# A change to a kernel

A Trainium2 kernel in raw Bass. Each change is traced through the code before it is run; then its result is given, and at the end why.

## The inputs

From the reference program:

~~~python
kernel_name = 'mk_lm_tower_d1_tok_ids256_r4_1782e4'
~~~

The reference program's inputs, by name, type and shape:

~~~text
x: int32 [64, 200]
L0_tok_item_emb: float32 [50001, 64]
L0_tok_pos_emb: float32 [200, 64]
L0_tok_ln0_w: float32 [64]
L0_tok_ln0_b: float32 [64]
L0_tok_cw: float32 [2, 101, 64, 2]
L0_tok_fln_w: float32 [2, 64]
L0_tok_fln_b: float32 [2, 64]
L0_tok_d1_w: float32 [2, 64, 256]
L0_tok_d1_b: float32 [2, 256]
L0_tok_d2_w: float32 [2, 256, 64]
L0_tok_d2_b: float32 [2, 64]
L0_tok_iln_w: float32 [2, 64]
L0_tok_iln_b: float32 [2, 64]
L0_attn_Wq: float32 [64, 512]
L0_attn_Wk: float32 [64, 512]
L0_attn_Wv: float32 [64, 512]
L0_attn_Wo: float32 [512, 64]
L0_ffn_Wr: float32 [64, 8]
L0_ffn_br: float32 [8]
L0_ffn_ln_g: float32 [8, 64]
L0_ffn_ln_b: float32 [8, 64]
L0_ffn_W1: float32 [8, 64, 256]
L0_ffn_b1: float32 [8, 256]
L0_ffn_W2: float32 [8, 256, 64]
L0_ffn_b2: float32 [8, 64]
~~~

## The kernel

This version passes the check below. Parts that the changes do not touch are left out, as marked.

~~~python
from contextlib import ExitStack
import concourse.bass as bass
from concourse import mybir
F32 = mybir.dt.float32
F16 = mybir.dt.float16
I32 = mybir.dt.int32
ALU = mybir.AluOpType
ACT = mybir.ActivationFunctionType
AX_X = mybir.AxisListType.X
RMAX = bass.bass_isa.ReduceOp.max
BATCH = 64
SEQ = 200
HID = 64
DFF = 256
HEADS = 8
EXPERTS = 8
EDIM = 256
LAYERS = 2
P = 128
S = SEQ // 2
TILES = 2 * BATCH
GT = 8
GROUPS = TILES // GT
NC = GT // 2 * S
PT_ = 4
PAIRS = BATCH // 2
# ... lines 27 to 34 left out
ds = bass.ds
# ... lines 36 to 40 left out
def first(g):
    return isinstance(g, int) and g == 0
def pipelined(eng, count, unroll, stages):
    lag = max(k for _, k in stages)
    start = unroll
    while start < lag + 2:
        start += unroll
    start = min(start, count)
    rounds = (count - start) // unroll
    def one(step, phase):
        for stage, k in stages:
            if isinstance(step, int) and not 0 <= step - k < count:
                continue
            stage(step - k, (phase - k) % unroll)
    for step in range(start):
        one(step, step % unroll)
    if rounds:
        with eng.Fori(start // unroll, start // unroll + rounds) as i:
            for u in range(unroll):
                for stage, k in stages:
                    stage(i * unroll + (u - k), (u - k) % unroll)
    for step in range(start + rounds * unroll, count + lag):
        one(step, step % unroll)
def build(nc, x, emb, pos, ln0_w, ln0_b, cw, fln_w, fln_b, d1_w, d1_b, d2_w, d2_b, iln_w, iln_b,
          wq, wk, wv, wo, wr, br, ln_g, ln_b, w1, b1, w2, b2, dft_re, dft_im, eye, selector, iota8,
          kern_dram, turn_dram, out):
    ctx = ExitStack()
    names = {}
    def sem(name):
        if name not in names:
            names[name] = ctx.enter_context(nc.semaphore(name))
        return names[name]
    def sb(stack, name, shape, dt=F32):
        return stack.enter_context(nc.sbuf_tensor(name, shape, dt))
    def pb(stack, name, shape, dt=F32):
        return stack.enter_context(nc.psum_tensor(name, shape, dt))
    with ctx:
        X = sb(ctx, "X", [P, TILES, HID])
        EYE = sb(ctx, "EYE", [P, P])
        NHALF, PHALF = sb(ctx, "NHALF", [P, GT]), sb(ctx, "PHALF", [P, GT])
        EPS_T, EPS_L = sb(ctx, "EPS_T", [P, GT]), sb(ctx, "EPS_L", [P, GT])
# ... lines 82 to 86 left out
        FW = sb(ctx, "FW", [P, LAYERS])
# ... lines 88 to 93 left out
        W1S = sb(ctx, "W1S", [P, EXPERTS, EDIM], F16)
        WRS = sb(ctx, "WRS", [P, EXPERTS], F16)
        W2S = sb(ctx, "W2S", [P, EXPERTS, 2, HID])
        B1S = sb(ctx, "B1S", [P, EXPERTS, 2])
        B2S = sb(ctx, "B2S", [P, EXPERTS])
        BR = sb(ctx, "BR", [S, EXPERTS])
        SEL = sb(ctx, "SEL", [P, EXPERTS, HID], F16)
# ... lines 101 to 106 stand in the diff
            src = bass.AP(tensor=kern_dram.tensor, offset=(l * HID + g * CH) * LAGS, ap=[[1, S], [LAGS, CH], [1, SEQ]])
            sp.dma_start(T[g % NBUF][:], src).then_inc(sem(f"filter_loaded{g % NBUF}"), 16)
        with ExitStack() as st:
# ... lines 110 to 137 left out
            NT = 2 * GT
# ... lines 139 to 144 left out
            SUM, CEN, SQ = ([sb(st, f"n_{n}{i}", shape) for i in range(2)] for n, shape in
                            (("SUM", [P, NT]), ("CEN", [P, NT, HID]), ("SQ", [P, NT, HID])))
            SS, RS, RT = (sb(st, f"n_{n}", [P, NT]) for n in ("SS", "RS", "RT"))
            block = st.enter_context(nc.Block())
            @block.sync
            def _(sp):
# ... lines 151 to 221 left out
            def _(pool):
# ... lines 223 to 231 left out
            def _(act):
# ... lines 233 to 244 left out
                for g in range(NSTEPS):
                    act.wait_ge(sem("n_cen"), g + 1)
                    n = STEPS[g][1]
                    nc.scalar.activation(SQ[g % 2][:, 0:n], CEN[g % 2][:, 0:n], ACT.Square,
                                         scale=HID ** -0.5).then_inc(sem("n_sq"), 1)
            @block.tensor
            def _(pe):
# ... lines 252 to 273 left out
            def _(dve):
# ... lines 275 to 277 left out
                def centre(g, b):
                    t, n = STEPS[g]
                    for part in range(t // GT, -(-(t + n) // GT)):
                        dve.wait_ge(sem(f"gathered{part}"), 16 * min(GT, S - part * GT))
                    xg = X[:, t:t + n, :]
                    dve.wait_ge(sem("pos_filled"), g + 1)
                    nc.vector.tensor_tensor(xg, xg, POS[:, t:t + n, :], ALU.add).then_inc(sem("pos_added"), 1)
                    dve.wait_ge(sem("pos_added"), g + 1)
                    nc.vector.reduce_sum(SUM[b][:, 0:n], xg, AX_X).then_inc(sem("n_sum"), 1)
                    dve.wait_ge(sem("n_sum"), g + 1)
                    nc.vector.scalar_tensor_tensor(CEN[b][:, 0:n], SUM[b][:, 0:n].unsqueeze(2).broadcast_to([P, n, HID]),
                                                   -1.0 / HID, xg, ALU.mult, ALU.add).then_inc(sem("n_cen"), 1)
                def scale(g, b):
                    dve.wait_ge(sem("n_sq"), g + 1)
                    t, n = STEPS[g]
                    steps = [NEWTON * g]
                    def chain(ins):
                        ins.then_inc(sem("n_newton"), 1)
                        steps[0] += 1
                        dve.wait_ge(sem("n_newton"), steps[0])
                    v = nc.vector
                    ss, rs, rt = SS[:, 0:n], RS[:, 0:n], RT[:, 0:n]
                    chain(v.reduce_sum(ss, SQ[b][:, 0:n], AX_X))
                    chain(v.tensor_scalar(ss, ss, EPS_TOK, None, ALU.add))
                    chain(v.tensor_scalar(rs.bitcast(I32), ss.bitcast(I32), -0.5, float(0x5F3759DF), ALU.mult, ALU.add))
                    for _ in range(ROOTS):
                        chain(v.tensor_tensor(rt, rs, rs, ALU.mult))
                        chain(v.scalar_tensor_tensor(rt, rt, -0.5, ss, ALU.mult, ALU.mult))
                        chain(v.scalar_tensor_tensor(rs, rt, 1.5, rs, ALU.add, ALU.mult))
                    v.tensor_tensor(X[:, t:t + n, :], CEN[b][:, 0:n], rs.unsqueeze(2).broadcast_to([P, n, HID]),
                                    ALU.mult).then_inc(sem("n_norm"), 1)
# ... lines 309 to 321 left out
                def link(ins):
                    ins.then_inc(sem("prepared"), 1)
                    count[0] += 1
                    dve.wait_ge(sem("prepared"), count[0])
# ... lines 326 to 363 left out
        for l in range(LAYERS):
            with ExitStack() as lay:
                with ExitStack() as st:
# ... lines 367 to 370 left out
                    def _(sp):
# ... lines 372 to 375 left out
                    def _(pe):
# ... lines 377 to 391 left out
                    def _(dve):
# ... lines 393 to 400 left out
                with ExitStack() as st:
                    def two(name, shape, dt=F32):
                        return [sb(st, f"{name}{l}_{i}", shape, dt) for i in range(2)]
                    SUM, SS, RS = two("f_SUM", [S, 2, GT]), two("f_SS", [S, 2, GT]), two("f_RS", [S, 2, GT])
                    CEN, SQ = two("f_CEN", [S, 2, GT, HID]), two("f_SQ", [S, 2, GT, HID])
                    XN = two("f_XN", [S, GT, HID])
# ... lines 407 to 410 left out
                    PT = pb(st, f"f_PT{l}", [P, 512])
                    PH = [pb(st, f"f_PH{l}_{i}", [P, 512]) for i in range(4)]
# ... lines 413 to 418 left out
                    if not last_layer:
                        @block.sync
                        def _(sp):
# ... lines 422 to 424 left out
                    def _(dve):
                        def centre(k, src, g, b):
                            nc.vector.reduce_sum(SUM[b][:, k, :], src, AX_X).then_inc(sem(f"f_sum{k}"), 1)
                            dve.wait_ge(sem(f"f_sum{k}"), gb + g + 1)
                            nc.vector.scalar_tensor_tensor(
                                CEN[b][:, k], SUM[b][:, k, :].unsqueeze(2).broadcast_to([S, GT, HID]),
                                -1.0 / HID, src, ALU.mult, ALU.add).then_inc(sem(f"f_cen{k}"), 1)
                        def squares(k, g, b):
                            dve.wait_ge(sem(f"f_sq{k}"), gb + g + 1)
                            nc.vector.reduce_sum(SS[b][:, k, :], SQ[b][:, k], AX_X).then_inc(sem(f"f_ss{k}"), 1)
                        def scale_in(g, b):
# ... lines 436 to 438 left out
                            nc.vector.tensor_tensor(XN[b][:], CEN[b][:, 0],
                                                    RS[b][:, 0, :].unsqueeze(2).broadcast_to([S, GT, HID]),
                                                    ALU.mult).then_inc(sem("f_norm0"), 1)
                        def residual(g, b):
# ... lines 443 to 446 left out
                            nc.vector.scalar_tensor_tensor(R[b][:], PY[b][:, 0:NC], D2B[:, l:l + 1], XT[b][:], ALU.add,
                                                           ALU.add).then_inc(sem("f_r"), 1)
# ... lines 449 to 453 left out
                        def affine_out(g, b):
                            dve.wait_ge(sem("f_rs1"), gb + g + 1)
                            nc.vector.tensor_tensor(HB[b][:], CEN[b][:, 1], RS[b][:, 1, :].unsqueeze(2).broadcast_to([S, GT, HID]),
                                                    ALU.mult).then_inc(sem("f_norm1"), 1)
                            dve.wait_ge(sem("f_norm1"), gb + g + 1)
                            nc.vector.tensor_tensor(HB[b][:], HB[b][:], LASTW[:].unsqueeze(1).broadcast_to([S, GT, HID]),
                                                    ALU.mult).then_inc(sem("f_lastw"), 1)
# ... lines 461 to 468 left out
                    def _(act):
                        def square(k, g, b):
                            act.wait_ge(sem(f"f_cen{k}"), gb + g + 1)
                            nc.scalar.activation(SQ[b][:, k], CEN[b][:, k], ACT.Square, scale=HID ** -0.5).then_inc(sem(f"f_sq{k}"), 1)
                        def affine(g, b):
# ... lines 474 to 476 left out
                            nc.scalar.activation(XT[b][:], PT[:, 0:NC], ACT.Identity, bias=FB[:, l:l + 1],
                                                 scale=FW[:, l:l + 1]).then_inc(sem("f_xt_sb"), 1)
# ... lines 479 to 489 left out
                    def _(pool):
                        def rstd(k, g, b):
                            pool.wait_ge(sem(f"f_ss{k}"), gb + g + 1)
                            nc.gpsimd.tensor_tensor(RS[b][:, k, :], SS[b][:, k, :], EPS_T[0:S, :], ALU.add).then_inc(sem(f"f_var{k}"), 1)
                            pool.wait_ge(sem(f"f_var{k}"), gb + g + 1)
                            nc.gpsimd.tensor_tensor(RS[b][:, k, :], RS[b][:, k, :], NHALF[0:S, 0:GT],
                                                    ALU.pow).then_inc(sem(f"f_rs{k}"), 1)
                        def scale_out(g, b):
                            pool.wait_ge(sem("f_rs1"), gb + g + 1)
                            nc.gpsimd.tensor_tensor(X[0:S, ds(g * GT, GT), :], CEN[b][:, 1],
                                                    RS[b][:, 1, :].unsqueeze(2).broadcast_to([S, GT, HID]),
                                                    ALU.mult).then_inc(sem("f_norm1"), 1)
# ... lines 502 to 504 left out
                    def _(pe):
                        def transpose_in(g, b):
                            pe.wait_ge(sem("f_norm0"), gb + g + 1)
                            if not first(g):
                                pe.wait_ge(sem("f_xt_sb"), gb + g)
                            for p in range(GT // 2):
                                last = nc.tensor.transpose(PT[:, p * S:(p + 1) * S], XN[b][:, 2 * p:2 * p + 2, :],
                                                           EYE[0:S, 0:S])
                            last.then_inc(sem("f_xt"), 1)
# ... lines 514 to 530 left out
                        def transpose_out(g, b):
                            pe.wait_ge(sem("f_r"), gb + g + 1)
                            if not first(g):
                                pe.wait_ge(sem("f_cen1"), gb + g)
                            for p in range(GT // 2):
                                last = nc.tensor.transpose(PR[:, 2 * p:2 * p + 2, :], R[b][:, p * S:(p + 1) * S],
# ... lines 537 to 542 stand in the diff
            SUM, SS, RS = two("a_SUM", [S, PT_]), two("a_SS", [S, PT_]), two("a_RS", [S, PT_])
            CEN, SQ, XN = two("a_CEN", [S, PT_, HID]), two("a_SQ", [S, PT_, HID]), two("a_XN", [S, PT_, 2, HID])
            H2, L2 = two("a_H2", [P, NC], F16), two("a_L2", [P, NC], F16)
            U = two("a_U", [S, PT_, HEADS, HID])
            TS = two("a_TS", [P, 2, NC], F16)
            AT = two("a_AT", [S, 2, NC])
# ... lines 549 to 551 left out
            PU = pb(st, "a_PU", [P, 512])
            PT = PU
            fSUM, fSS, fRS = (sb(st, f"x_{n}", [S, 2, GT]) for n in ("SUM", "SS", "RS"))
            fCEN, fSQ = (sb(st, f"x_{n}", [S, 2, GT, HID]) for n in ("CEN", "SQ"))
            fXN, fHB = (sb(st, f"x_{n}", [S, GT, HID]) for n in ("XN", "HB"))
            fXT, fR = (sb(st, f"x_{n}", [P, NC]) for n in ("XT", "R"))
            fG = sb(st, "x_G", [P, 4, NC])
            PF = pb(st, "x_PF", [P, 512])
            PFR = PF[0:S, :].rearrange("s (t h) -> s t h", h=HID)
            L1 = LAYERS - 1
            PTT = pb(st, "a_PTT", [P, 512])
            PO = pb(st, "a_PO", [P, 512])
            PS = [pb(st, f"a_PS{i}", [P, 2, 512]) for i in range(2)]
# ... lines 565 to 570 stand in the diff
                begin()
                main(0)
                main(1)
                with eng.Fori(2, GROUPS - AHEAD) as g:
                    main(g)
                for g in range(GROUPS - AHEAD, GROUPS):
                    main(g)
            def fed(g):
                return not isinstance(g, int) or 0 <= g < GROUPS - AHEAD
            def along(step, g, k):
                if fed(g):
                    step(g, k)
                if fed(g - 1):
# ... lines 584 to 589 stand in the diff
                    nc.vector.scalar_tensor_tensor(CEN[b][:], SUM[b][:].unsqueeze(2).broadcast_to([S, PT_, HID]),
                                                   -1.0 / HID, tiles_of(p), ALU.mult, ALU.add).then_inc(sem("a_cen"), 1)
                def squares(p, b):
                    dve.wait_ge(sem("a_sq"), p + 1)
                    nc.vector.reduce_sum(SS[b][:], SQ[b][:], AX_X).then_inc(sem("a_ss"), 1)
                def scale(p, b):
                    dve.wait_ge(sem("a_rs"), p + 1)
                    if late(p):
                        dve.wait_ge(sem("a_xt"), p - 1)
                    nc.vector.tensor_tensor(XN[b][:], CEN[b][:].unsqueeze(2).broadcast_to([S, PT_, 2, HID]),
                                            RS[b][:].unsqueeze(2).unsqueeze(3).broadcast_to([S, PT_, 2, HID]),
                                            ALU.mult).then_inc(sem("a_norm"), 1)
                def low(p, b):
                    dve.wait_ge(sem("a_h2"), 2 * p + 2)
                    nc.vector.tensor_tensor(L2[b][:], PT[:, 0:NC], H2[b][:], ALU.subtract).then_inc(sem("a_l2"), 1)
# ... lines 605 to 608 left out
                def query_low(n, h):
# ... lines 610 to 612 left out
                    nc.vector.tensor_tensor(ts[other, h % 2, :], PTT[own, 0:NC], ts[own, h % 2, :],
                                            ALU.subtract).then_inc(sem("a_tlow"), 1)
                def feed_forward(g, k):
# ... lines 616 to 619 left out
                    if k in (1, 15):
# ... lines 621 to 624 left out
                        v.reduce_sum(fSUM[:, i, :], src, AX_X).then_inc(sem(f"x_sum{i}"), 1)
                        dve.wait_ge(sem(f"x_sum{i}"), g + 1)
                        v.scalar_tensor_tensor(fCEN[:, i], wide(fSUM[:, i, :]), -1.0 / HID, src, ALU.mult,
                                               ALU.add).then_inc(sem(f"x_cen{i}"), 1)
                    if k in (4, 18):
                        i = k // 18
                        dve.wait_ge(sem(f"x_sq{i}"), g + 1)
                        v.reduce_sum(fSS[:, i, :], fSQ[:, i], AX_X).then_inc(sem(f"x_ss{i}"), 1)
                    if k in (6, 21):
# ... lines 634 to 637 left out
                        v.tensor_tensor((fXN, fHB)[i][:], fCEN[:, i], wide(fRS[:, i, :]), ALU.mult).then_inc(sem(f"x_norm{i}"), 1)
                    if k == 13:
                        dve.wait_ge(sem("x_y"), g + 1)
                        v.scalar_tensor_tensor(fR[:], PF[:, 0:NC], D2B[:, L1:L1 + 1], fXT[:], ALU.add,
                                               ALU.add).then_inc(sem("x_r"), 1)
                def constant(p, b):
                    dve.wait_ge(sem("a_c"), p + 1)
                    nc.vector.tensor_scalar(CB[b][:], PU[:, 2 * P:2 * P + 1], SC[:, 1:2], None, ALU.mult).then_inc(sem("a_cb"), 1)
                def add(p):
                    dve.wait_ge(sem("a_ot"), p + 1)
                    xv = tiles_of(p).rearrange("s (b u) d -> s u b d", u=2)
                    nc.vector.tensor_tensor(xv, xv, PU[0:S, 0:2 * P].rearrange("s (u b d) -> s u b d", u=2, b=2),
                                            ALU.add).then_inc(sem("a_added"), 1)
                def begin():
                    centre(0, 0)
                    squares(0, 0)
                    scale(0, 0)
                    low(0, 0)
                    query_low(0, 0)
                    query_low(1, 1)
                    for i in range(PT_):
                        values(0, 0, i)
                def main(g):
                    for b in range(2):
                        p = 2 * g + b
                        nxt, nb = p + 1, 1 - b
                        for h in range(HEADS):
# ... lines 665 to 678 left out
                            if h == 3:
                                constant(p, b)
                                if exists(p - 1):
                                    add(p - 1)
                                if exists(nxt):
                                    scale(nxt, nb)
# ... lines 685 to 694 stand in the diff
                    pool.wait_ge(sem("a_var"), p + 1)
                    nc.gpsimd.tensor_tensor(RS[b][:], RS[b][:], NHALF[0:S, 0:PT_], ALU.pow).then_inc(sem("a_rs"), 1)
                def feed_forward(g, i):
                    pool.wait_ge(sem(f"x_ss{i}"), g + 1)
                    nc.gpsimd.tensor_tensor(fRS[:, i, :], fSS[:, i, :], EPS_T[0:S, :], ALU.add).then_inc(sem(f"x_var{i}"), 1)
                    pool.wait_ge(sem(f"x_var{i}"), g + 1)
                    nc.gpsimd.tensor_tensor(fRS[:, i, :], fRS[:, i, :], NHALF[0:S, :], ALU.pow).then_inc(sem(f"x_rs{i}"), 1)
                def affine(g):
                    pool.wait_ge(sem("x_norm1"), g + 1)
                    nc.gpsimd.tensor_tensor(fHB[:], fHB[:], LASTW[:].unsqueeze(1).broadcast_to([S, GT, HID]),
                                            ALU.mult).then_inc(sem("x_w"), 1)
                    pool.wait_ge(sem("x_w"), g + 1)
                    nc.gpsimd.tensor_tensor(X[0:S, ds((g + AHEAD) * GT, GT), :], fHB[:],
                                            LASTB[:].unsqueeze(1).broadcast_to([S, GT, HID]),
                                            ALU.add).then_inc(sem("x_b"), 1)
                def main(g):
# ... lines 711 to 714 left out
                        feed_forward(g, 0)
                    if fed(g - 1):
                        affine(g - 1)
# ... lines 718 to 725 stand in the diff
                def high(p, b):
                    act.wait_ge(sem("a_xt"), p + 1)
                    for bb in range(2):
                        cols = slice(bb * SEQ, (bb + 1) * SEQ)
                        nc.scalar.activation(H2[b][:, cols], PT[:, cols], ACT.Identity,
                                             accum_out=XS[b][:, bb:bb + 1]).then_inc(sem("a_h2"), 1)
                def query_high(pair, h):
                    own = slice((h % 2) * HID, (h % 2 + 1) * HID)
                    act.wait_ge(sem("a_t"), pair + 1)
                    nc.scalar.copy(TS[h // 2 % 2][own, h % 2, :], PTT[own, 0:NC]).then_inc(sem("a_tcast"), 1)
                def feed_forward(g, k):
                    if k in (2, 17):
                        i = k // 17
                        act.wait_ge(sem(f"x_cen{i}"), g + 1)
                        nc.scalar.activation(fSQ[:, i], fCEN[:, i], ACT.Square, scale=HID ** -0.5).then_inc(sem(f"x_sq{i}"), 1)
                    if k == 7:
                        act.wait_ge(sem("x_xt"), g + 1)
                        nc.scalar.activation(fXT[:], PF[:, 0:NC], ACT.Identity, bias=FB[:, L1:L1 + 1],
                                             scale=FW[:, L1:L1 + 1]).then_inc(sem("x_xt_sb"), 1)
# ... lines 745 to 749 left out
                def tanh(n, k):
# ... lines 751 to 753 left out
                    nc.scalar.activation(AT[k][:], PS[k][0:S, :, 0:NC], ACT.Tanh,
                                         scale=SC[0:S, 0:1]).then_inc(sem("a_tanh"), 1)
                def relu(p, b):
                    act.wait_ge(sem("a_av"), (p + 1) * HEADS)
# ... lines 758 to 760 left out
                    nc.scalar.activation(RO[b][:], PO[:, 0:SEQ], ACT.Relu, bias=CB[b][:], scale=SC[:, 1:2]).then_inc(sem("a_relu"), 1)
                def begin():
                    square(0, 0)
                    high(0, 0)
                    query_high(0, 0)
                    query_high(0, 1)
                def main(g):
                    for b in range(2):
                        p = 2 * g + b
                        nxt, nb = p + 1, 1 - b
                        for h in range(HEADS):
# ... lines 772 to 775 left out
                            if exists(nxt):
                                if h == 1:
                                    square(nxt, nb)
                                if h == 4:
                                    high(nxt, nb)
# ... lines 781 to 790 stand in the diff
                        pe.wait_ge(sem("a_u_sb"), p * PT_)
                    for i in range(PT_):
                        last = nc.tensor.transpose(PT[:, i * S:(i + 1) * S],
                                                   XN[b][:, i, :, :], EYE[0:S, 0:S])
                    last.then_inc(sem("a_xt"), 1)
                def values(p, b, i):
# ... lines 797 to 799 left out
                    cols = slice(i * S, (i + 1) * S)
                    nc.tensor.matmul(PU[0:S, :], H2[b][:, cols], BS[:], start=True, stop=False)
                    nc.tensor.matmul(PU[0:S, :], L2[b][:, cols], BS[:], start=False, stop=True).then_inc(sem("a_u"), 1)
                def query(pair, b, h):
                    if not first(pair):
                        pe.wait_ge(sem("a_tlow"), 2 * pair)
                    w = AS[:, h:h + 2, :]
                    nc.tensor.matmul(PTT[:, 0:NC], w, H2[b][:], start=True, stop=False)
                    nc.tensor.matmul(PTT[:, 0:NC], w, L2[b][:], start=False, stop=True).then_inc(sem("a_t"), 1)
# ... lines 809 to 836 left out
                def scores(n, b, h):
                    pe.wait_ge(sem("a_tlow"), n + 1)
                    if late(n):
                        pe.wait_ge(sem("a_tanh"), n - 1)
                    for bb in range(2):
                        for jc in range(2):
                            cols = slice((2 * bb + jc) * S, (2 * bb + jc + 1) * S)
# ... lines 844 to 866 left out
                def begin():
                    transpose_in(0, 0)
                    pe.wait_ge(sem("a_l2"), 1)
                    query(0, 0, 0)
                    for i in range(PT_):
                        values(0, 0, i)
                def main(g):
                    for b in range(2):
                        p = 2 * g + b
                        nxt, nb = p + 1, 1 - b
                        for h in range(HEADS):
# ... lines 878 to 908 left out
                                mix(n - 1, b, h - 1)
                            if h == 5 and exists(nxt):
# ... lines 911 to 924 stand in the diff
            ETILE = sb(st, "m_E", [S, GT])
            WG = sb(st, "m_WG", [S, GT, EXPERTS])
            WP = sb(st, "m_WP", [S, GT, P], F16)
            EYE16 = sb(st, "m_EYE16", [S, S], F16)
            WT = two("m_WT", [P, 2, NC], F16)
            G = two("m_G", [P, 2, 2, NC])
# ... lines 931 to 935 left out
            PT = [pb(st, f"m_PT{i}", [P, 512]) for i in range(2)]
            PL = PT[0]
            PH = [pb(st, f"m_PH{i}", [P, 512]) for i in range(4)]
# ... lines 939 to 946 left out
            def _(sp):
                for g in range(GROUPS):
                    sp.wait_ge(sem("m_out"), g + 1)
                    sp.dma_start(out_v[:, g * GT:(g + 1) * GT, :], OUT[g % 2][:]).then_inc(sem(f"m_stored{g % 2}"), 16)
                for b in range(2):
                    sp.wait_ge(sem(f"m_stored{b}"), 16 * (GROUPS // 2))
            NR = 20
            @block.vector
            def _(dve):
                nc.vector.memset(WP[:], 0.0).then_inc(sem("m_init"), 1)
                nc.vector.memset(ZERO[:], 0.0).then_inc(sem("m_init"), 1)
# ... lines 958 to 983 stand in the diff
                        ins.then_inc(sem("m_route"), 1)
                        step[0] = step[0] + 1
                        dve.wait_ge(sem("m_route"), step[0])
                    def bc(t):
                        return t[:].unsqueeze(2).broadcast_to([S, GT, EXPERTS])
                    iota = IOTA[:].unsqueeze(1).broadcast_to([S, GT, EXPERTS])
                    v = nc.vector
                    if part == 0:
# ... lines 992 to 998 stand in the diff
                        link(v.tensor_tensor(EQ[:], EQ[:], iota, ALU.mult))
                        link(v.tensor_reduce(I1[:], EQ[:], AX_X, ALU.min))
                        link(v.tensor_tensor(OH1[:], iota, bc(I1), ALU.is_equal))
                    elif part == 1:
                        link(v.scalar_tensor_tensor(LOG[:], OH1[:], -1e38, LOG[:], ALU.mult, ALU.add))
                        link(v.reduce_max(M2[:], LOG[:], AX_X))
# ... lines 1005 to 1008 left out
                        v.tensor_tensor(DF[:], M2[:], M1[:], ALU.subtract).then_inc(sem("m_diff"), 1)
                    else:
# ... lines 1011 to 1020 left out
                        v.tensor_tensor(WP[:, :, HID:HID + EXPERTS], WG[:], WP[:, :, 0:EXPERTS],
                                        ALU.subtract).then_inc(sem("m_wp"), 1)
                def weigh(n, e):
# ... lines 1024 to 1029 left out
                    nc.vector.scalar_tensor_tensor(YW[e % 2][:], PY[:, 0:NC], B2S[:, e:e + 1], WBS[e % 2][:],
                                                   ALU.add, ALU.mult).then_inc(sem("m_yw"), 1)
                def finish(g, b):
                    dve.wait_ge(sem("m_ot"), g + 1)
                    if late(g):
                        if isinstance(g, int):
                            dve.wait_ge(sem(f"m_stored{b}"), 16 * (g // 2))
# ... lines 1037 to 1051 stand in the diff
                def main(g, b):
                    nxt, nb = g + 1, 1 - b
                    for e in range(EXPERTS):
# ... lines 1055 to 1068 left out
                        if exists(nxt) and e == 0:
                            centre(nxt, nb)
                        if exists(nxt) and e >= 5:
                            route(nxt, nb, e - 5)
                pipelined(dve, GROUPS, 2, [(begin, 0), (main, 1)])
                weigh(GROUPS * EXPERTS - 1, EXPERTS - 1)
                finish(GROUPS - 1, (GROUPS - 1) % 2)
# ... lines 1076 to 1105 stand in the diff
                def accumulate(n, e, b):
                    pool.wait_ge(sem("m_yw"), n + 1)
                    if e == 0:
                        nc.gpsimd.tensor_tensor(ACC[b][:], YW[0][:], ZERO[:], ALU.add).then_inc(sem("m_acc"), 1)
                    else:
                        pool.wait_ge(sem("m_acc"), n)
# ... lines 1112 to 1119 stand in the diff
                    for e in range(EXPERTS):
                        n = g * EXPERTS + e
                        if exists(nxt):
                            if e == 2:
                                rstd(nxt, nb)
# ... lines 1125 to 1130 left out
                        elif exists(g - 1):
                            accumulate(n - 1, EXPERTS - 1, nb)
                pipelined(pool, GROUPS, 2, [(begin, 0), (main, 1)])
# ... lines 1134 to 1146 stand in the diff
                def gelu(n, e):
                    if late(n):
                        act.wait_ge(sem("m_y"), n - 1)
                    for i in range(4):
                        k, c = divmod(i, 2)
# ... lines 1152 to 1161 stand in the diff
                        gelu(g * EXPERTS + e, e)
                        if e == 0:
                            weights(g, b)
                        if exists(nxt):
                            if e == 1:
# ... lines 1167 to 1193 stand in the diff
                    for t in range(GT):
                        last = nc.tensor.transpose(PW16[:, t * S:(t + 1) * S], WP[:, t, :], EYE16[:])
                    last.then_inc(sem("m_wt_ps"), 1)
                def up(n, e, b, i):
                    k, c = divmod(i, 2)
# ... lines 1199 to 1206 stand in the diff
                        pe.wait_ge(sem("m_yw"), n)
                    if e == 0:
                        pe.wait_ge(sem("m_wt"), group + 1)
# ... lines 1210 to 1219 left out
                def transpose_out(g, b):
                    pe.wait_ge(sem("m_acc"), EXPERTS * (g + 1))
                    for p in range(GT // 2):
                        last = nc.tensor.transpose(PT[0][0:S, p * P:(p + 1) * P], ACC[b][:, p * S:(p + 1) * S], EYE[:])
# ... lines 1224 to 1230 stand in the diff
                    for e in range(EXPERTS):
                        n = g * EXPERTS + e
                        for i in range(4):
# ... lines 1234 to 1287 left out
~~~

## The check

Each version is built for the chip and then run in the instruction-level simulator with its race detector on. The run must end, and the outputs must be finite and agree with the reference within bounds. A version can fail by a data race, a semaphore race, a deadlock, NaN or inf, wrong values, a read of memory that it has not written, or a refusal by the build. The simulator fills memory that was never written with NaN and refuses most reads of bytes that still belong to an earlier tile. The race detector takes semaphore waits and drains, with what follows from them, as order. Queue order serves between TensorE's matmuls and transposes, except in the row-tile case below; on another engine it does not order a compute instruction's write after an earlier compute instruction's read, whatever the distance. It also counts as data races, when nothing orders them, two engines on one PSUM bank and 32-partition quadrant, reads included; two matmuls from different row tiles of one tiling mode into one bank and quadrant; and two Pool instructions in which different Q7 cores both read or both write the same 16 partitions, the cores being counted from each operand's start partition. A wait on an engine's compute instruction covers its earlier compute instructions. Most reads of SBUF or PSUM bytes last written under another tensor's name are refused, padding included.

## Change 1, to the kernel above

~~~diff
--- before.py
+++ after.py
@@ -101,6 +101,10 @@
         IOTA = sb(ctx, "IOTA", [S, EXPERTS])
         MX = sb(ctx, "MX", [P, 4])
         SC = sb(ctx, "SC", [P, 4])
+        ESUM, ESS, ERS, ERV, EVR = ([sb(ctx, f"m_{n}_{i}", [S, GT]) for i in range(2)] for n in ("SUM", "SS", "RS", "RV", "VR"))
+        ECEN, ESQ = ([sb(ctx, f"m_{n}_{i}", [S, GT, HID]) for i in range(2)] for n in ("CEN", "SQ"))
+        EXN = [sb(ctx, f"m_XN_{i}", [S, GT, 2, HID]) for i in range(2)]
+        EH2, EL2 = ([sb(ctx, f"m_{n}_{i}", [P, 2, NC], F16) for i in range(2)] for n in ("H2", "L2"))
         zs = ctx.enter_context(ExitStack())
         T = [sb(zs, f"T{i}", [S, CH, SEQ]) for i in range(NBUF)]
         def load_filter(sp, l, g):
@@ -537,6 +541,75 @@
                                                            EYE[:])
                             last.then_inc(sem("f_rt"), 1)
                         pipelined(pe, count, 2, [(transpose_in, 1), (down, 2), (transpose_out, 3), (up, 1)])
+        def expert_norm_vector(dve, PT):
+            def tiles_of(g):
+                return X[0:S, ds(g * GT, GT), :]
+            def centre(g, b):
+                nc.vector.reduce_sum(ESUM[b][:], tiles_of(g), AX_X).then_inc(sem("m_sum"), 1)
+                dve.wait_ge(sem("m_sum"), g + 1)
+                nc.vector.scalar_tensor_tensor(ECEN[b][:], ESUM[b][:].unsqueeze(2).broadcast_to([S, GT, HID]),
+                                               -1.0 / HID, tiles_of(g), ALU.mult, ALU.add).then_inc(sem("m_cen"), 1)
+            def squares(g, b):
+                dve.wait_ge(sem("m_sq"), g + 1)
+                nc.vector.reduce_sum(ESS[b][:], ESQ[b][:], AX_X).then_inc(sem("m_ss"), 1)
+            def scale(g, b):
+                dve.wait_ge(sem("m_rs"), g + 1)
+                nc.vector.tensor_tensor(EXN[b][:], ECEN[b][:].unsqueeze(2).broadcast_to([S, GT, 2, HID]),
+                                        ERS[b][:].unsqueeze(2).unsqueeze(3).broadcast_to([S, GT, 2, HID]),
+                                        ALU.mult).then_inc(sem("m_norm"), 1)
+            def low(g, b):
+                for i in range(2):
+                    dve.wait_ge(sem("m_h2"), 2 * g + i + 1)
+                    nc.vector.tensor_tensor(EL2[b][:, i, :], PT[i][:, 0:NC], EH2[b][:, i, :],
+                                            ALU.subtract).then_inc(sem("m_l2"), 1)
+            return centre, squares, scale, low
+        def expert_norm_pool(pool):
+            def rstd(g, b):
+                step = [3 * g]
+                def link(ins):
+                    ins.then_inc(sem("m_stat"), 1)
+                    step[0] = step[0] + 1
+                    pool.wait_ge(sem("m_stat"), step[0])
+                q = nc.gpsimd
+                pool.wait_ge(sem("m_ss"), g + 1)
+                link(q.tensor_tensor(ERV[b][:], ESS[b][:], EPS_L[0:S, :], ALU.add))
+                link(q.tensor_tensor(EVR[b][:], ERV[b][:], EPS_L[0:S, :], ALU.mult))
+                link(q.tensor_tensor(EVR[b][:], EVR[b][:], ESS[b][:], ALU.add))
+                q.tensor_tensor(ERS[b][:], EVR[b][:], NHALF[0:S, 0:GT], ALU.pow).then_inc(sem("m_rs"), 1)
+            def logit_scale(g, b):
+                step = [3 * g]
+                def link(ins):
+                    ins.then_inc(sem("m_stat2"), 1)
+                    step[0] = step[0] + 1
+                    pool.wait_ge(sem("m_stat2"), step[0])
+                q = nc.gpsimd
+                pool.wait_ge(sem("m_rs"), g + 1)
+                link(q.tensor_tensor(ERV[b][:], ERV[b][:], NHALF[0:S, 0:GT], ALU.pow))
+                link(q.tensor_tensor(ERV[b][:], ERV[b][:], EVR[b][:], ALU.mult))
+                link(q.tensor_tensor(ERV[b][:], ERV[b][:], ERS[b][:], ALU.mult))
+                q.tensor_tensor(ERV[b][:], ERV[b][:], SC[0:S, 3:4].broadcast_to([S, GT]), ALU.mult).then_inc(sem("m_rv"), 1)
+            return rstd, logit_scale
+        def expert_norm_scalar(act, PT):
+            def square(g, b):
+                act.wait_ge(sem("m_cen"), g + 1)
+                nc.scalar.activation(ESQ[b][:], ECEN[b][:], ACT.Square, scale=HID ** -0.5).then_inc(sem("m_sq"), 1)
+            def high(g, b):
+                act.wait_ge(sem("m_xt"), g + 1)
+                for i in range(2):
+                    nc.scalar.copy(EH2[b][:, i, :], PT[i][:, 0:NC]).then_inc(sem("m_h2"), 1)
+            return square, high
+        def expert_norm_tensor(pe, PT):
+            def transpose_in(g, b):
+                pe.wait_ge(sem("m_norm"), g + 1)
+                if not first(g):
+                    pe.wait_ge(sem("m_wt"), g)
+                if not isinstance(g, int) or g >= 2:
+                    pe.wait_ge(sem("m_out"), g - 1)
+                for t in range(GT):
+                    last = nc.tensor.transpose(PT[t // 4][:, (t % 4) * S:(t % 4 + 1) * S],
+                                               EXN[b][:, t, :, :], EYE[0:S, 0:S])
+                last.then_inc(sem("m_xt"), 1)
+            return transpose_in
         with ExitStack() as st:
             def two(name, shape, dt=F32):
                 return [sb(st, f"{name}_{i}", shape, dt) for i in range(2)]
@@ -565,6 +638,8 @@
             block = st.enter_context(nc.Block())
             def exists(p):
                 return not isinstance(p, int) or 0 <= p < PAIRS
+            def last_pair(p):
+                return isinstance(p, int) and p == PAIRS - 1
             def tiles_of(p):
                 return X[0:S, ds(p * PT_, PT_), :]
             def grouped(eng, begin, main):
@@ -584,6 +659,7 @@
                     step(g - 1, 2 * HEADS + k)
             @block.vector
             def _(dve):
+                expert_centre, expert_squares, expert_scale, expert_low = expert_norm_vector(dve, (PF, PTT))
                 def centre(p, b):
                     nc.vector.reduce_sum(SUM[b][:], tiles_of(p), AX_X).then_inc(sem("a_sum"), 1)
                     dve.wait_ge(sem("a_sum"), p + 1)
@@ -685,10 +761,19 @@
                             if h >= 5 and exists(nxt):
                                 values(nxt, nb, h - 5)
                             along(feed_forward, g, b * HEADS + h)
+                            if last_pair(p):
+                                if h == 1:
+                                    expert_centre(0, 0)
+                                if h == 3:
+                                    expert_squares(0, 0)
+                                if h == 6:
+                                    expert_scale(0, 0)
                 grouped(dve, begin, main)
                 add(PAIRS - 1)
+                expert_low(0, 0)
             @block.gpsimd
             def _(pool):
+                expert_rstd, expert_logit_scale = expert_norm_pool(pool)
                 def rstd(p, b):
                     pool.wait_ge(sem("a_ss"), p + 1)
                     nc.gpsimd.tensor_tensor(RS[b][:], SS[b][:], EPS_L[0:S, 0:PT_], ALU.add).then_inc(sem("a_var"), 1)
@@ -718,8 +803,11 @@
                     if exists(2 * g + 2):
                         rstd(2 * g + 2, 0)
                 grouped(pool, lambda: rstd(0, 0), main)
+                expert_rstd(0, 0)
+                expert_logit_scale(0, 0)
             @block.scalar
             def _(act):
+                expert_square, expert_high = expert_norm_scalar(act, (PF, PTT))
                 def square(p, b):
                     act.wait_ge(sem("a_cen"), p + 1)
                     nc.scalar.activation(SQ[b][:], CEN[b][:], ACT.Square, scale=HID ** -0.5).then_inc(sem("a_sq"), 1)
@@ -781,10 +869,14 @@
                             along(feed_forward, g, b * HEADS + h)
                             if h == 0 and exists(p - 1):
                                 relu(p - 1, nb)
+                            if last_pair(p) and h == 2:
+                                expert_square(0, 0)
                 grouped(act, begin, main)
                 relu(PAIRS - 1, (PAIRS - 1) % 2)
+                expert_high(0, 0)
             @block.tensor
             def _(pe):
+                expert_transpose = expert_norm_tensor(pe, (PF, PTT))
                 def transpose_in(p, b):
                     pe.wait_ge(sem("a_norm"), p + 1)
                     if not first(p):
@@ -911,14 +1003,13 @@
                                 values(nxt, nb, 0)
                 grouped(pe, begin, main)
                 mix(PAIRS * HEADS - 1, (PAIRS - 1) % 2, HEADS - 1)
+                pe.wait_ge(sem("a_tlow"), PAIRS * HEADS)
+                expert_transpose(0, 0)
                 transpose_out(PAIRS - 1, (PAIRS - 1) % 2)
         zs.close()
         with ExitStack() as st:
             def two(name, shape, dt=F32):
                 return [sb(st, f"{name}_{i}", shape, dt) for i in range(2)]
-            SUM, SS, RS, RV, VR = (two(f"m_{n}", [S, GT]) for n in ("SUM", "SS", "RS", "RV", "VR"))
-            CEN, SQ, XN = two("m_CEN", [S, GT, HID]), two("m_SQ", [S, GT, HID]), two("m_XN", [S, GT, 2, HID])
-            H2, L2 = two("m_H2", [P, 2, NC], F16), two("m_L2", [P, 2, NC], F16)
             LOG, EQ, OH1, OH2 = (sb(st, f"m_{n}", [S, GT, EXPERTS]) for n in ("LOG", "EQ", "OH1", "OH2"))
             M1, M2, I1, I2, DF, EX, WA, WB_ = (sb(st, f"m_{n}", [S, GT]) for n in
                                                ("M1", "M2", "I1", "I2", "DF", "EX", "WA", "WB"))
@@ -958,26 +1049,7 @@
                 nc.vector.memset(ETILE[:], 2.718281828459045).then_inc(sem("m_init"), 1)
                 nc.vector.tensor_copy(EYE16[:], EYE[0:S, 0:S]).then_inc(sem("m_init"), 1)
                 dve.wait_ge(sem("m_init"), 4)
-                def tiles_of(g):
-                    return X[0:S, ds(g * GT, GT), :]
-                def centre(g, b):
-                    nc.vector.reduce_sum(SUM[b][:], tiles_of(g), AX_X).then_inc(sem("m_sum"), 1)
-                    dve.wait_ge(sem("m_sum"), g + 1)
-                    nc.vector.scalar_tensor_tensor(CEN[b][:], SUM[b][:].unsqueeze(2).broadcast_to([S, GT, HID]),
-                                                   -1.0 / HID, tiles_of(g), ALU.mult, ALU.add).then_inc(sem("m_cen"), 1)
-                def squares(g, b):
-                    dve.wait_ge(sem("m_sq"), g + 1)
-                    nc.vector.reduce_sum(SS[b][:], SQ[b][:], AX_X).then_inc(sem("m_ss"), 1)
-                def scale(g, b):
-                    dve.wait_ge(sem("m_rs"), g + 1)
-                    nc.vector.tensor_tensor(XN[b][:], CEN[b][:].unsqueeze(2).broadcast_to([S, GT, 2, HID]),
-                                            RS[b][:].unsqueeze(2).unsqueeze(3).broadcast_to([S, GT, 2, HID]),
-                                            ALU.mult).then_inc(sem("m_norm"), 1)
-                def low(g, b):
-                    for i in range(2):
-                        dve.wait_ge(sem("m_h2"), 2 * g + i + 1)
-                        nc.vector.tensor_tensor(L2[b][:, i, :], PT[i][:, 0:NC], H2[b][:, i, :],
-                                                ALU.subtract).then_inc(sem("m_l2"), 1)
+                centre, squares, scale, low = expert_norm_vector(dve, PT)
                 def route(g, b, part):
                     step = [NR * g + (0, 7, 13)[part]]
                     def link(ins):
@@ -992,7 +1064,7 @@
                         dve.wait_ge(sem("m_logits"), g + 1)
                         dve.wait_ge(sem("m_rv"), g + 1)
                         link(v.tensor_tensor(LOG[:], PL[0:S, 0:GT * EXPERTS].rearrange("s (t e) -> s t e", e=EXPERTS),
-                                             bc(RV[b]), ALU.mult))
+                                             bc(ERV[b]), ALU.mult))
                         link(v.tensor_tensor(LOG[:], LOG[:], BR[:].unsqueeze(1).broadcast_to([S, GT, EXPERTS]), ALU.add))
                         link(v.reduce_max(M1[:], LOG[:], AX_X))
                         link(v.tensor_tensor(EQ[:], LOG[:], bc(M1), ALU.is_equal))
@@ -1037,15 +1109,11 @@
                         else:
                             dve.wait_ge(sem(f"m_stored{b}"), (g - b) * 8)
                     nc.vector.tensor_tensor(OUT[b][:].rearrange("s (k p) d -> s p k d", k=2),
-                                            tiles_of(g).rearrange("s (k p) d -> s p k d", k=2),
+                                            X[0:S, ds(g * GT, GT), :].rearrange("s (k p) d -> s p k d", k=2),
                                             PT[0][0:S, :].rearrange("s (p k d) -> s p k d", p=GT // 2, k=2),
                                             ALU.add).then_inc(sem("m_out"), 1)
                 def begin(g, b):
                     if first(g):
-                        centre(0, 0)
-                        squares(0, 0)
-                        scale(0, 0)
-                        low(0, 0)
                         route(0, 0, 0)
                         route(0, 0, 1)
                         route(0, 0, 2)
@@ -1076,30 +1144,7 @@
             @block.gpsimd
             def _(pool):
                 pool.wait_ge(sem("m_init"), 4)
-                def rstd(g, b):
-                    step = [3 * g]
-                    def link(ins):
-                        ins.then_inc(sem("m_stat"), 1)
-                        step[0] = step[0] + 1
-                        pool.wait_ge(sem("m_stat"), step[0])
-                    q = nc.gpsimd
-                    pool.wait_ge(sem("m_ss"), g + 1)
-                    link(q.tensor_tensor(RV[b][:], SS[b][:], EPS_L[0:S, :], ALU.add))
-                    link(q.tensor_tensor(VR[b][:], RV[b][:], EPS_L[0:S, :], ALU.mult))
-                    link(q.tensor_tensor(VR[b][:], VR[b][:], SS[b][:], ALU.add))
-                    q.tensor_tensor(RS[b][:], VR[b][:], NHALF[0:S, 0:GT], ALU.pow).then_inc(sem("m_rs"), 1)
-                def logit_scale(g, b):
-                    step = [3 * g]
-                    def link(ins):
-                        ins.then_inc(sem("m_stat2"), 1)
-                        step[0] = step[0] + 1
-                        pool.wait_ge(sem("m_stat2"), step[0])
-                    q = nc.gpsimd
-                    pool.wait_ge(sem("m_rs"), g + 1)
-                    link(q.tensor_tensor(RV[b][:], RV[b][:], NHALF[0:S, 0:GT], ALU.pow))
-                    link(q.tensor_tensor(RV[b][:], RV[b][:], VR[b][:], ALU.mult))
-                    link(q.tensor_tensor(RV[b][:], RV[b][:], RS[b][:], ALU.mult))
-                    q.tensor_tensor(RV[b][:], RV[b][:], SC[0:S, 3:4].broadcast_to([S, GT]), ALU.mult).then_inc(sem("m_rv"), 1)
+                rstd, logit_scale = expert_norm_pool(pool)
                 def exponent(g, b):
                     pool.wait_ge(sem("m_diff"), g + 1)
                     nc.gpsimd.tensor_tensor(EX[:], ETILE[:], DF[:], ALU.pow).then_inc(sem("m_exp"), 1)
@@ -1112,8 +1157,6 @@
                         nc.gpsimd.tensor_tensor(ACC[b][:], ACC[b][:], YW[e % 2][:], ALU.add).then_inc(sem("m_acc"), 1)
                 def begin(g, b):
                     if first(g):
-                        rstd(0, 0)
-                        logit_scale(0, 0)
                         exponent(0, 0)
                 def main(g, b):
                     nxt, nb = g + 1, 1 - b
@@ -1134,13 +1177,7 @@
                 accumulate(GROUPS * EXPERTS - 1, EXPERTS - 1, (GROUPS - 1) % 2)
             @block.scalar
             def _(act):
-                def square(g, b):
-                    act.wait_ge(sem("m_cen"), g + 1)
-                    nc.scalar.activation(SQ[b][:], CEN[b][:], ACT.Square, scale=HID ** -0.5).then_inc(sem("m_sq"), 1)
-                def high(g, b):
-                    act.wait_ge(sem("m_xt"), g + 1)
-                    for i in range(2):
-                        nc.scalar.copy(H2[b][:, i, :], PT[i][:, 0:NC]).then_inc(sem("m_h2"), 1)
+                square, high = expert_norm_scalar(act, PT)
                 def weights(g, b):
                     act.wait_ge(sem("m_wt_ps"), g + 1)
                     nc.scalar.copy(WT[b][:].rearrange("p k c -> p (k c)"), PW16).then_inc(sem("m_wt"), 1)
@@ -1152,10 +1189,6 @@
                         act.wait_ge(sem("m_h"), 4 * n + i + 1)
                         nc.scalar.activation(G[e % 2][:, k, c, :], PH[i][:, 0:NC], ACT.Gelu, bias=B1S[:, e, c:c + 1],
                                              scale=SC[:, 2:3]).then_inc(sem("m_gelu"), 1)
-                def begin(g, b):
-                    if first(g):
-                        square(0, 0)
-                        high(0, 0)
                 def main(g, b):
                     nxt, nb = g + 1, 1 - b
                     for e in range(EXPERTS):
@@ -1167,27 +1200,18 @@
                                 square(nxt, nb)
                             if e == 4:
                                 high(nxt, nb)
-                pipelined(act, GROUPS, 2, [(begin, 0), (main, 1)])
+                pipelined(act, GROUPS, 2, [(main, 0)])
             @block.tensor
             def _(pe):
                 pe.wait_ge(sem("m_init"), 4)
-                def transpose_in(g, b):
-                    pe.wait_ge(sem("m_norm"), g + 1)
-                    if not first(g):
-                        pe.wait_ge(sem("m_wt"), g)
-                    if not isinstance(g, int) or g >= 2:
-                        pe.wait_ge(sem("m_out"), g - 1)
-                    for t in range(GT):
-                        last = nc.tensor.transpose(PT[t // 4][:, (t % 4) * S:(t % 4 + 1) * S],
-                                                   XN[b][:, t, :, :], EYE[0:S, 0:S])
-                    last.then_inc(sem("m_xt"), 1)
+                transpose_in = expert_norm_tensor(pe, PT)
                 def logits(g, b):
                     pe.wait_ge(sem("m_l2"), 2 * g + 2)
                     for t in range(GT):
                         cols = slice((t % 4) * S, (t % 4 + 1) * S)
                         o = PL[0:S, t * EXPERTS:(t + 1) * EXPERTS]
-                        nc.tensor.matmul(o, H2[b][:, t // 4, cols], WRS[:], start=True, stop=False)
-                        last = nc.tensor.matmul(o, L2[b][:, t // 4, cols], WRS[:], start=False, stop=True)
+                        nc.tensor.matmul(o, EH2[b][:, t // 4, cols], WRS[:], start=True, stop=False)
+                        last = nc.tensor.matmul(o, EL2[b][:, t // 4, cols], WRS[:], start=False, stop=True)
                     last.then_inc(sem("m_logits"), 1)
                 def transpose_weights(g, b):
                     pe.wait_ge(sem("m_wp"), g + 1)
@@ -1199,8 +1223,8 @@
                     if not first(n):
                         pe.wait_ge(sem("m_gelu"), 4 * n + i - 3)
                     w = W1S[:, e, c * P:(c + 1) * P]
-                    nc.tensor.matmul(PH[i][:, 0:NC], w, H2[b][:, k, :], start=True, stop=False)
-                    nc.tensor.matmul(PH[i][:, 0:NC], w, L2[b][:, k, :], start=False, stop=True).then_inc(sem("m_h"), 1)
+                    nc.tensor.matmul(PH[i][:, 0:NC], w, EH2[b][:, k, :], start=True, stop=False)
+                    nc.tensor.matmul(PH[i][:, 0:NC], w, EL2[b][:, k, :], start=False, stop=True).then_inc(sem("m_h"), 1)
                 def down(n, e, b, group):
                     if not first(n):
                         pe.wait_ge(sem("m_wbs"), n)
@@ -1224,7 +1248,6 @@
                     last.then_inc(sem("m_ot"), 1)
                 def begin(g, b):
                     if first(g):
-                        transpose_in(0, 0)
                         logits(0, 0)
                 def main(g, b):
                     nxt, nb = g + 1, 1 - b
~~~

### Trace

**1. Hunks in order.**
- Hunk 1: ESUM, ESS, ERS, ERV, EVR, ECEN, ESQ, EXN, EH2, EL2 are allocated in `ctx`, ahead of `zs`.
- Hunk 2: four factories, `expert_norm_vector/pool/scalar/tensor`, on semaphores m_sum, m_cen, m_sq, m_ss, m_stat, m_rs, m_stat2, m_rv, m_norm, m_xt, m_h2, m_l2.
- Hunk 3: `last_pair`. Hunk 4: the vector factory in attention with banks (PF, PTT).
- Hunk 5: vector calls at h 1, 3, 6 of pair 31, `expert_low` after `add(PAIRS - 1)`, and the Pool factory.
- Hunk 6: Pool calls after its loop, and the scalar factory.
- Hunk 7: `expert_square` at h 2, `expert_high` after the last relu, and the tensor factory.
- Hunk 8: PE waits a_tlow, then `expert_transpose(0, 0)`; the expert block's old allocations go.
- Hunks 9 to 11: DVE helpers replaced, RV becomes ERV, `finish` reads X directly, DVE `begin` loses its norm of group 0.
- Hunks 12, 13: Pool helpers replaced, `begin` keeps `exponent`.
- Hunks 14 to 16: ACT helpers replaced, ACT `begin` removed, and `pipelined(act, GROUPS, 2, [(main, 0)])`.
- Hunks 17 to 19: PE helper replaced, operands renamed, `begin` loses `transpose_in(0, 0)`.

**2. Space.** NC = 400. The small tensors take 5·2·32 = 320 B, ECEN and ESQ 8192 B, EXN 8192 B, EH2 and EL2 6400 B: 23104 B per partition, now live in every phase. CH, NBUF and several tensors are in left-out lines, so no total can be formed. This stays an unquantified build risk.

**3. Is X[0:S, 0:8] final when `expert_centre(0, 0)` reads it?** Group 0 is tiles 0 to 7, that is pairs 0 and 1, written by `add(0)` and `add(1)` on DVE. Each later `centre(p)` waits on a_sum, a DVE increment issued after those adds, and such a wait covers earlier DVE instructions. The sum-to-centre step inside is closed by `dve.wait_ge(sem("m_sum"), g + 1)`.

**4. Can the norm chain in pair 31 stall the queues?** DVE at h 3 waits m_sq ≥ 1. ACT gives it at the end of h 2, after `act.wait_ge(sem("m_cen"), 1)`, which DVE met at h 1. DVE then gives m_ss, and Pool, whose last pair work is rstd(31), adds and powers and gives m_rs = 1. DVE waits for that at h 6. The Pool instructions are separated by `link` waits, and `logit_scale` waits m_rs before touching ERV. All its operands start at partition 0, so cores match. Some of ACT's and PE's per-head lines are left out; from the printed ones, ACT reaching h 2 needs nothing that DVE issues after h 3.

**5. Does `expert_transpose` overwrite PF or PTT while either is read?** PTT's last readers are query_high and query_low; PE waits `a_tlow` ≥ 32·8 = 256. query_low subtracts what query_high wrote, though its own wait is in a left-out line. PF's printed DVE reads (k 13, with PFR read at the centre) precede the last query_low in DVE's queue, for any AHEAD of at least 1. AHEAD itself is left out. ACT's k 7 copy precedes the down work, whose result DVE read.
PE then needs m_norm ≥ 1, given at h 6 before DVE's `add(31)`, so PE can go on to `transpose_out(31)`. ACT's relu(31) needs a_av 256 from the mix issued before the transpose, so no cycle appears. `expert_high` waits m_xt, and `expert_low` reads bank i only after m_h2 ≥ i + 1. While ACT copies PTT, DVE can read PF: different banks. `add(31)` and transpose_out use PU.

**6. Are the new operands legal and written?** PSUM is touched only by PE, ACT and DVE; Pool touches only SBUF. EH2 and EL2 are SBUF F16, written in full by 400-column copies and subtractions. `low` takes one PSUM input and one SBUF input. The tensors keep one name across both blocks, so the later reads of EH2, EL2 and ERV are of bytes written under that name. SC column 3's writer is left out.

**7. Do the counts continue in the expert block?** PE `logits(0,0)` waits m_l2 ≥ 2, already reached. Route 0 waits m_rv ≥ 1, also reached. Group 1 waits m_norm ≥ 2, m_sum ≥ 2 and so on; these follow from the single set already counted. The m_wt wait still protects PT before transpose_in(1).

**8. What loop does each engine now run?** For DVE and Pool the stages are `(begin, 0), (main, 1)`. lag = 1 and start = 2; `while start < lag + 2` gives 2 < 3, so start = 4. rounds = (16 − 4)//2 = 6. The Fori covers steps 4 to 15, thus main(3) to main(14), and the tail `range(16, 17)` calls main(15) with an integer. There `exists(16)` is false. Old ACT had the same shape.

New ACT has lag = 0. start = 2, and 2 < 2 is false, so start stays 2. rounds = (16 − 2)//2 = 7. Integer steps are main(0) and main(1). The Fori runs i = 1 to 7:
- first trip: groups 2 and 3;
- middle trip i = 4: groups 8 and 9;
- last trip i = 7: groups 14 and 15, as `i * unroll + (u - k)` with k = 0.

The tail is `range(16, 16)`, empty. So main(15) is never traced with an integer.

**9. Does `exists(nxt)` stop the last trip?** In attention the guard is `not isinstance(p, int) or 0 <= p < PAIRS`. The expert block's definition falls in left-out lines, but it is decided while the body is traced. One traced body for u = 1 serves groups 3, 5, ..., 15. Groups 3 to 13 must issue square(nxt), since DVE `squares` for groups 4 to 14 waits m_sq. The same body therefore issues it at group 15, with nxt = 16. Leaving the block out would starve group 4 instead.

**10. Follow group 15 on ACT.** At e 1, `square(16, 0)` runs `act.wait_ge(sem("m_cen"), g + 1)`, which is m_cen ≥ 17. The increments are one from attention (group 0) and one per DVE `centre(nxt)` for nxt = 1 to 15: 16 in all. DVE's main(15) is integer and issues no centre for 16. No printed line gives a seventeenth.

ACT stops at e 1 of group 15, after gelu for e 0 and 1. The gelus for e 2 to 7 are never issued. PE's later `up` waits on m_gelu and its down work needs G, so m_y stops, then m_yw, m_acc and m_ot. `finish(15)` waits m_ot ≥ 16 for ever, and SP waits m_out ≥ 16.

**11. Weighing.** The attention-side move closes at the printed waits. The certain fault, on every schedule, is ACT's shortened pipeline: dropping the lag puts group 15 inside the Fori, where the next-group guard cannot turn off. Ahead of it stands only the possible lack of SBUF for 23104 more bytes, which the printed lines cannot settle. The forecast is a hang in the last expert group.

Verdict before the run: it deadlocks (chance of passing: 4 in 100).

### Result

The version deadlocked.

~~~text
DeadlockException: Deadlock detected!
simulate(): machine quiescent with 23 timeline(s) still parked — deadlock:
  The program has branches, so an instruction said to be still to come may never run.
  Core 0: ACT is stuck at I-6931 (Activation, kernel.py:595): m_c
~~~

## Trying a fix

Step 10 already finds it: ACT parked at an Activation, instruction I-6931, kernel.py:595, fits `square(16, 0)` waiting for m_cen ≥ 17 when only 16 increments exist. The message is cut after "m_c", so m_cen is the likely reading. Step 8 names the line: `[(main, 0)]`.

~~~diff
--- before.py
+++ after.py
@@ -1201,5 +1201,5 @@
                             if e == 4:
                                 high(nxt, nb)
-                pipelined(act, GROUPS, 2, [(main, 0)])
+                pipelined(act, GROUPS, 2, [(main, 1)])
             @block.tensor
             def _(pe):
~~~

With lag 1, start becomes 4 and the Fori runs steps 4 to 15, hence groups 3 to 14. Step 16 calls `main(15)` with an integer, where `exists(16)` should be false, so ACT needs only 16 m_cen increments. Buffer parity is kept by `(phase - k) % unroll`. No storage is added, and the build already accepted the larger tensors. What remains is a race or wrong value hidden behind the hang, chiefly around PF and PTT, which looks unlikely. Chance of passing: 92 in 100.

The patched version passed the check.

The run confirms that the one-line patch cures the fault in the simulator; it was not run on a chip. It adds no wait and gives up nothing: ACT's `begin` stays removed and group 0's norm stays in attention. No other printed `pipelined` call lost its lag. The forecast's "should be false" leaned on the expert block's unprinted `exists`, and the finished run agrees with it. Counted from the diff's line numbers, kernel.py:595 is the Activation in `square`, and the wait in front of it is on m_cen, so the cut name is settled.

## Why change 1 failed

A wait on a semaphore that is raised by 1 each time, as m_cen is, needs as many increments as its count, in the last group too; the rule comes from the code. Before the change, `(begin, 0), (main, 1)` supplied the lag that put `main(15)` in the integer tail. A chip would hang too (not run), since the Trainium skill's page on debugging hangs lists unsatisfiable semaphore waits as a cause.

The trace in hindsight. Steps 8 to 10 decided it, and their counts hold, as do the 23104 bytes. Step 1 is false in its "Hunks 17 to 19": the diff has 18 hunks, and the PE helper is replaced in the 16th, beside the `pipelined` line. Step 10's last sentence is false about DVE: `weigh` gives m_yw and stands before `finish(15)` in DVE's queue, so once m_yw stops, DVE does not reach the wait for m_ot ≥ 16; the hang is the same. Step 9 rested on an unprinted definition of the expert block's `exists`; the result bears its inference out. Steps 2, 4, 5 and 6 also leaned on left-out lines. The first result settles step 2's space doubt, since the version was built, and the patched version keeps the same allocations and attention-side calls, so those hold in the simulator.

To carry over. When a stage is removed from a software-pipelined loop helper, recompute the lag, the peeled steps and the last loop trip. A guard that only an integer index can switch off drops the guarded work only for a group that is traced with an integer index.
